# A change to a kernel

A Trainium2 kernel in raw Bass. Each change is traced through the code before it is run; then its result is given, and at the end why.

## The inputs

From the reference program:

~~~python
kernel_name = 'mk_decoder_postln_d1_seqx_r4_3c8a14'
~~~

The reference program's inputs, by name, type and shape:

~~~text
x: float32 [16, 128, 256]
ctx_1024: float32 [16, 128, 256]
L0_attn_wq: float32 [16, 256, 16]
L0_attn_bq: float32 [16, 1, 16]
L0_attn_wk: float32 [16, 256, 16]
L0_attn_bk: float32 [16, 1, 16]
L0_attn_wv: float32 [16, 256, 16]
L0_attn_bv: float32 [16, 1, 16]
L0_attn_wo: float32 [256, 256]
L0_attn_bo: float32 [256]
L0_xattn_w: float32 [256]
L0_xattn_u: float32 [256]
L0_ffn_Wg: float32 [8, 256]
L0_ffn_W1: float32 [8, 256, 1024]
L0_ffn_b1: float32 [8, 1024]
L0_ffn_W2: float32 [8, 1024, 256]
L0_ffn_b2: float32 [8, 256]
~~~

## The kernel

This version passes the check below. Parts that the changes do not touch are left out, as marked.

~~~python
import itertools
from contextlib import ExitStack
import concourse.bass as bass
from concourse import mybir
F32 = mybir.dt.float32
F32R = mybir.dt.float32r
F16 = mybir.dt.float16
BF16 = mybir.dt.bfloat16
ALU = mybir.AluOpType
ACT = mybir.ActivationFunctionType
AX_X = mybir.AxisListType.X
P = 128
EPS = 1e-5
def decoder_layer(nc, x, ctx_in, wq, wk, wv, wo, cols, bv, bo, wg, w1, b1, w2, b2, out):
    B, S, D = x.shape
    E, _, F = w1.shape
    H = 16
    DH = D // H
    C = D // P
    HC = H // C
    HQ = HC // 2
    FC = F // P
    G = FC // 2
    PAIR = 2
    NPAIR = B // PAIR
    TOK = PAIR * S
    BOTH = 2 * TOK
    VW = DH + 1
    TWO = 2 * DH
    QUADS = PAIR * C * 2
    UNITS = PAIR * C
    PW = C * F // G
    assert S == P and C == 2 and DH == 16 and BOTH == 512 and NPAIR * PAIR == B
    assert len(JOIN) == NPAIR
    VISITS = JOIN[-1] + E
    KEPT = range(E, JOIN[-2] + E)
    def active(n):
        return [p for p in range(NPAIR) if JOIN[p] <= n < JOIN[p] + E]
    def ring(n):
        return sorted(active(n), key=lambda p: p % 3)
    def units(n):
        return FC if len(active(n)) == 2 else G
    def plan():
        ups = [(n, u) for n in range(VISITS) for u in range(units(n))]
        lines, downs = [[] for _ in range(VISITS)], 0
        for g, (n, u) in enumerate(ups):
            lines[n].append(("U", n, u))
            while downs + LAG + (ups[downs][1] == 0) <= g:
                lines[n].append(("D",) + ups[downs])
                downs += 1
        return lines[:-1] + [lines[-1] + [("D",) + unit for unit in ups[downs:]]]
    ITEMS = plan()
    LINE = [item for line in ITEMS for item in line]
    LAST_DOWN = [max(i for i, (kind, m, _) in enumerate(LINE) if kind == "D" and m == n) for n in range(VISITS)]
    def table(n):
        if n == 0:
            return FREE_FIRST
        return FREE[len(active(n - 1)) - 1][len(active(n)) - 1]
    def splits(n, k):
        return [(n + d, i, q) for d, i, q in table(n).get(k, []) if n + d < VISITS and n + d not in KEPT]
    def loads(n, k):
        return [(n + d, i, q) for d, i, q in table(n).get(k, []) if n + d in KEPT]
    def up_before(i):
        return [LINE[i - 1][1:]] if i > 0 and LINE[i - 1][0] == "U" else []
    def ended(i):
        return [(n, [p for p in range(NPAIR) if n == JOIN[p] + E - 1]) for n in range(VISITS - 1) if LAST_DOWN[n] == i]
    FIRST_UNIT = list(itertools.accumulate((units(n) for n in range(VISITS)), initial=0))
    FIRST_ITEM = list(itertools.accumulate((len(line) for line in ITEMS), initial=0))
    PIECES = FIRST_PIECES + [piece for n in range(VISITS) for k in range(len(ITEMS[n])) for piece in splits(n, k)]
    EVACUATED = list(itertools.accumulate((PAIR * len(active(n)) for n in range(VISITS)), initial=0))
    def down_banks(n):
        return [n % 2] if len(active(n)) == 1 else [0, 1]
    def freed(n, a):
        users = [m for m in range(n) if down_banks(n)[a] in down_banks(m)]
        return EVACUATED[users[-1]] + PAIR * (down_banks(users[-1]).index(down_banks(n)[a]) + 1) if users else 0
    def last_reader(n, q):
        return FIRST_UNIT[n] + (q + 1) * (units(n) // G) - 1
    def places(p):
        if p == 0:
            return {}
        if p <= len(EARLY):
            return EARLY[p - 1]
        return {s: FIRST_ITEM[JOIN[p]] + at for s, at in STEADY.items()}
    AT = [places(p) for p in range(NPAIR)]
    def steps(item):
        return [(p, s) for p in range(NPAIR) for s, at in AT[p].items() if at == item]
    with ExitStack() as ctx:
        def sb(name, shape, dt=F32):
            return ctx.enter_context(nc.sbuf_tensor(name, shape, dt))
        def sem(name):
            return ctx.enter_context(nc.semaphore(name))
# ... lines 92 to 125 left out
        v_hi, v_mid, v_lo = (v_cat[:, :, :, i * VW:(i + 1) * VW] for i in range(3))
        pv_sum = sb("pv_sum", [P, 2, HC, VW])
        neg_max = sb("neg_max", [P, QUADS, HQ])
        probs = sb("probs", [P, 2, 2, HQ, S])
        pt_hi = sb("pt_hi", [P, 2, 2, HQ, S], F16)
        pt_lo = sb("pt_lo", [P, 2, 2, HQ, S], F16)
        inv_sum = sb("inv_sum", [P, UNITS, HC])
        att = sb("att", [P, PAIR, D])
        att_hi = sb("att_hi", [P, C, PAIR * S], F32R)
        att_lo = sb("att_lo", [P, C, PAIR * S], F32R)
        y1 = sb("y1", [P, PAIR, D])
        spare = sb("spare", [P, 1])
        stats = sb("stats", [P, PAIR, 6])
# ... lines 139 to 174 left out
        up_two = ctx.enter_context(nc.psum_tensor("up_ps", [P, 2, BOTH], F32))
        down_two = ctx.enter_context(nc.psum_tensor("down_ps", [P, 2, 512], F32))
        bank_two = [ctx.enter_context(nc.psum_tensor(f"bank{i}", [P, 2, 512], F32)) for i in range(2)]
# ... lines 178 to 180 left out
        def piece(w, i, q):
            if i == 0:
                return w[:].rearrange("p (c f) -> p c f", c=C)[:, :, q * F // G:(q + 1) * F // G]
            return w[:].rearrange("p (c d) -> p c d", c=FC)[:, q * FC // G:(q + 1) * FC // G, :]
        w_parts = nc.dram_tensor("w_parts", [E, 2, 2, G, P, PW], F32, kind="Internal").ap()
        def by_piece(t, i):
            return t.rearrange("p (c f) -> p c f", c=C if i == 0 else FC // G)
        def raw(m, i):
            return w_raw[:, m % RAW].rearrange("p (c f) -> p c f", c=C if i == 0 else FC // G)
        def turn_of(n):
            return n if n < E else n - len(KEPT)
        def sequence(n, i, q):
            return PIECES.index((n, i, q))
        def by_chunk(t):
            return t.rearrange("p (c n) -> p c n", c=C)
        def by_head(t):
            return t.rearrange("p (h t) -> p h t", h=HQ)
        def by_tile(t):
            return t.rearrange("p (j d) -> p j d", j=PAIR)
        def by_cjt(t):
            return t.rearrange("p (c j t) -> p c j t", c=C, j=PAIR)
# ... lines 202 to 228 left out
        max_ready = sem("max_ready")
        shifted = sem("shifted")
        probs_ready = sem("probs_ready")
        pt_ps = sem("pt_ps")
        pt_hi_ready = sem("pt_hi_ready")
        pt_ready = sem("pt_ready")
        pv_ps = sem("pv_ps")
        pv_summed = sem("pv_summed")
        inv_ready = sem("inv_ready")
        att_ready = sem("att_ready")
        att_t_ps = sem("att_t_ps")
        att_hi_ready = sem("att_hi_ready")
        att_t_ready = sem("att_t_ready")
# ... lines 242 to 292 left out
        CONSTS = 7
        def first(p):
            return p == 0
        def direct(p):
            return p < DIRECT
        def second(p):
            return p == 1
        def head_banks(p):
            if second(p):
                return down_ps[0], down_ps[1], down_ps[0], up_ps[0]
            if first(p):
                return bank[0], bank[2], bank[1], up_ps[0]
            return bank[3], bank[2], bank[1], bank[3]
        def k_chunk(p, c):
            return (bank[2], down_ps[0])[c][:, 0:TOK] if first(p) else by_chunk(head_banks(p)[1])[:, c, :]
        def q_chunk(p, c):
            return (bank[1], down_ps[1])[c][:, 0:TOK] if first(p) else by_chunk(head_banks(p)[2])[:, c, :]
        def chunk_done(p, c):
            return C * p + (c + 1 if first(p) else C)
        def back_bank(b, c):
            return by_chunk(bank[0])[:, c, :] if second(b) else bank[c][:, 0:TOK]
        def logits_bank(b):
            return bank[0] if first(b) else bank[2]
        def gate_banks(b):
            return (down_ps[1], down_ps[1]) if first(b) else (bank[1], bank[3]) if second(b) else (bank[0], bank[0])
        def score_banks(p, u):
            if first(p) and u == 1:
                return up_two, down_two
            if second(p) and u < 2:
                return bank_two[1], down_two
            return bank_two
        def by_tile_head(t, half=0):
            return t[:, :, half * 2 * S:(half + 1) * 2 * S].rearrange("p b (a t) -> p b a t", a=2)
        def half(p, u):
            return u // 3 if first(p) else u % 2
        def turned(p, u):
            return (down_ps, up_ps, up_ps, bank[2:4])[u] if first(p) else bank[2:4] if u % 2 == 0 else bank[0:2]
        def value_bank(p, u):
            return (down_ps[0], down_ps[1], bank[0], bank[1])[u] if first(p) else bank[2 - 2 * (u % 2)]
        def values_by_head(t):
            return t[:].rearrange("p j (h e) -> p j h e", h=H)
        block = ctx.enter_context(nc.Block())
        @block.sync
        def _(sp):
            def load_x(p):
                sp.wait_ge(xt_ps, p)
                sp.wait_ge(x_bo_ready, p)
                sp.dma_start(x_in[:], x[PAIR * p:PAIR * (p + 1)].rearrange("j s d -> s j d")).then_inc(x_loaded, 16)
            def load_ctx(p):
                sp.wait_ge(ctx_t_ps, p)
                sp.dma_start(ctx_sb[:], ctx_in[PAIR * p:PAIR * (p + 1)].rearrange("j s d -> s j d")).then_inc(ctx_loaded, 16)
            def load_piece(m):
                if m >= len(PIECES):
                    return
                n, i, q = PIECES[m]
                if m >= RAW:
                    before, which, part = PIECES[m - RAW]
                    sp.wait_ge((w1_ready, w2_ready)[which], G * turn_of(before) + part + 1)
                if i == 0:
                    src = w1[n % E].rearrange("(c p) f -> p c f", p=P)[:, :, q * F // G:(q + 1) * F // G]
                else:
                    src = w2[n % E].rearrange("(c p) d -> p c d", p=P)[:, q * FC // G:(q + 1) * FC // G, :]
                sp.dma_start(raw(m, i), src).then_inc(raw_loaded[m % RAW], 16)
            def keep(n, i, q):
                sp.wait_ge((w1_ready, w2_ready)[i], G * n + q + 1)
                for part, t in enumerate(((w1_hi, w1_lo), (w2_hi, w2_lo))[i]):
                    sp.dma_start(by_piece(w_parts[n, i, part, q], i), piece(t, i, q).bitcast(F32)).then_inc(kept[i][q], 16)
            def load_kept(n, i, q):
                sp.wait_ge(kept[i][q], 16 * 2 * E)
                sp.wait_ge((up_done, down_done)[i], last_reader(n - 1, q) + 1)
                for part, t in enumerate(((w1_hi, w1_lo), (w2_hi, w2_lo))[i]):
                    sp.dma_start(piece(t, i, q).bitcast(F32), by_piece(w_parts[n % E, i, part, q], i)).then_inc(kept_loaded[i][q], 16)
            def store(p):
                sp.wait_ge(out_ready, p + 1)
                sp.dma_start(out[PAIR * p:PAIR * (p + 1)].rearrange("j s d -> s j d"), acc[:, p % 2]).then_inc(stored, 16)
            sp.dma_start(x_in[:], x[0:PAIR].rearrange("j s d -> s j d")).then_inc(x_loaded, 16)
            for i in PROJECTIONS:
                sp.dma_start(projections[:, i], (wq, wk, wv, wo)[i].rearrange("(c p) d -> p c d", p=P)).then_inc(proj_loaded[i], 16)
            sp.dma_start(bqk[:], cols[:, 0:2, :]).then_inc(cols_loaded, 16)
            sp.dma_start(wu[:], cols[:, 2:4, :]).then_inc(cols_loaded, 16)
            sp.dma_start(bv_all[:], bv.rearrange("(a d) -> a d", a=1).to_broadcast([P, D])).then_inc(bv_loaded, 16)
            for m in range(3):
                load_piece(m)
            sp.dma_start(bo_all[:], bo.rearrange("(a d) -> a d", a=1).to_broadcast([P, D])).then_inc(consts_loaded, 16)
            for c in range(C):
                sp.dma_start(wg_raw[:, c, :], wg[c]).then_inc(consts_loaded, 16)
            sp.dma_start(b1_all[:], b1).then_inc(consts_loaded, 16)
            for i in range(3):
                sp.dma_start(b2_raw[i * E:(i + 1) * E], b2).then_inc(consts_loaded, 16)
            sp.dma_start(ctx_sb[:], ctx_in[0:PAIR].rearrange("j s d -> s j d")).then_inc(ctx_loaded, 16)
            for m in range(3, RAW - 4):
                load_piece(m)
            sp.wait_ge(proj_ready, 4)
            for m in range(RAW - 4, RAW):
                load_piece(m)
            load_x(1)
            for m in range(len(FIRST_PIECES)):
                load_piece(m + RAW)
            for first_piece in FIRST_PIECES:
                keep(*first_piece)
            load_ctx(1)
            for n in range(VISITS):
                for k in range(len(ITEMS[n])):
                    for visit, i, q in splits(n, k):
                        load_piece(sequence(visit, i, q) + RAW)
                    for visit, i, q in splits(n, k):
                        if visit < E:
                            keep(visit, i, q)
                    for visit, i, q in loads(n, k):
                        load_kept(visit, i, q)
# ... lines 403 to 412 left out
            store(NPAIR - 1)
            sp.wait_ge(stored, 16 * NPAIR)
        @block.tensor
        def _(pe):
            def product(ps, hi, lo, rhs_hi, rhs_lo, first=True, last=True):
                nc.tensor.matmul(ps, hi, rhs_hi, start=first, stop=False)
                nc.tensor.matmul(ps, hi, rhs_lo, start=False, stop=False)
                return nc.tensor.matmul(ps, lo, rhs_hi, start=False, stop=last)
            def project(ps, which, c):
                for kc in range(C):
                    cols = slice(c * P, (c + 1) * P)
                    mm = product(ps, proj_hi[:, which, kc, cols], proj_lo[:, which, kc, cols],
                                 xt_hi[:, kc, :], xt_lo[:, kc, :], kc == 0, kc == C - 1)
                return mm
            def project_rows(ps, which, j, rows_hi, rows_lo):
                for kc in range(C):
                    rows = slice(j * S, (j + 1) * S)
                    mm = product(ps, rows_hi[:, kc, rows], rows_lo[:, kc, rows],
                                 proj_hi[:, which, kc, :], proj_lo[:, which, kc, :], kc == 0, kc == C - 1)
                return mm
            def turn(dst, src):
                for c in range(C):
                    for j in range(PAIR):
                        mm = nc.tensor.transpose(dst[:, c, j * S:(j + 1) * S], src[:, j, c * P:(c + 1) * P], ident[:])
                return mm
            def scores(p, u):
                c, j = divmod(u, PAIR)
                rows = slice(j * S, (j + 1) * S)
                if j == 0:
                    pe.wait_ge(kd_ready, C * p + c + 1)
                    pe.wait_ge(q_ready, chunk_done(p, c))
                if u == 2 and not first(p):
                    pe.wait_ge(att_ready, UNITS * p + 2)
                    if second(p - 1):
                        pe.wait_ge(x2_biased, p)
                if first(p) and u == 1:
                    pe.wait_ge(k_rest_ready, C)
                    pe.wait_ge(q_ready, C)
                    pe.wait_ge(v_step, 1)
                if first(p) and u == 2:
                    pe.wait_ge(probs_ready, 2)
                for last, (q, k) in enumerate(((q_hi, 0), (q_hi, 1), (q_lo, 0))):
                    for r in range(HC // 2):
                        at = slice(r * TWO, (r + 1) * TWO)
                        mm = nc.tensor.matmul(by_tile_head(score_banks(p, u)[r // 2], half(p, u))[:, r % 2], q[at, c, rows],
                                              kd[at, k, c, :, rows], start=last == 0, stop=last == 2)
                        if last == 2 and r % 2:
                            mm.then_inc(scores_ps, 1)
            def turn_probs(p, u):
                if first(p) and u == 0:
                    pe.wait_ge(probs_ready, 4)
                if first(p) and u == 2:
                    pe.wait_ge(pt_ready, 4)
                if first(p) and u == 3:
                    pe.wait_ge(probs_ready, QUADS)
                if not first(p) and u % 2 == 0:
                    if direct(p):
                        pe.wait_ge(probs_ready, QUADS * p + 2 * u + 4)
                    else:
                        pe.wait_ge(shifted, QUADS * (p - DIRECT) + 2 * u + 4)
                if second(p) and u == 1:
                    pe.wait_ge(route_step, 1)
                for i in range(2):
                    g = 2 * u + i
                    pe.wait_ge(probs_ready, QUADS * p + (g + 1))
                    for h in range(HQ):
                        mm = nc.tensor.transpose(by_head(turned(p, u)[i])[:, h, :], probs[:, u % 2, i, h, :], ident[:])
                    mm.then_inc(pt_ps, 1)
            def weigh_values(p, u):
                c, j = divmod(u, PAIR)
                if u == 0:
                    pe.wait_ge(v_step, 5 * (p + 1))
                if first(p) and u >= 2:
                    pe.wait_ge(probs_ready, QUADS)
                for i in range(2):
                    pe.wait_ge(pt_ready, QUADS * p + (2 * u + i + 1))
                    for h in range(HQ):
                        slot = i * HQ + h
                        ps = value_bank(p, u)[:, slot * 3 * VW:(slot + 1) * 3 * VW]
                        head = c * HC + i * HQ + h
                        hi, lo = pt_hi[:, u % 2, i, h, :], pt_lo[:, u % 2, i, h, :]
                        nc.tensor.matmul(ps, hi, v_cat[:, j, head, :], start=True, stop=False, skip_group_check=True)
                        mm = nc.tensor.matmul(ps[:, 0:2 * VW], lo, v_cat[:, j, head, 0:2 * VW], start=False, stop=True,
                                              skip_group_check=True)
                    mm.then_inc(pv_ps, 1)
            def attend(p, s):
                x_ps, k_bank, q_bank, v_bank = head_banks(p)
                if s == X:
                    pe.wait_ge(x_loaded, 16 * (p + 1))
                    if second(p):
                        pe.wait_ge(att_ready, 1)
                    if p > 1:
                        pe.wait_ge(y1_sum, p)
# ... lines 506 to 526 left out
                        pe.wait_ge(route_step, 5 * (p - 1) + 1)
                    if p > 2:
                        pe.wait_ge(x2_biased, p)
                for u in range(UNITS):
                    if s == SCORES[u]:
                        scores(p, u)
                    if s == TURN[u]:
                        turn_probs(p, u)
                    if s == VALUES[u]:
                        weigh_values(p, u)
                if s == ATT:
                    pe.wait_ge(att_ready, UNITS * (p + 1))
                    turn(by_chunk(bank[2]), att).then_inc(att_t_ps, 1)
                if s == WO:
# ... lines 541 to 557 left out
            def route(b, part):
# ... lines 559 to 574 left out
                            nc.tensor.matmul(ps, x2t_hi[:, kc, b % 3, rows], wg_both[:, kc].rearrange("p k e -> p (k e)"),
                                             start=kc == 0, stop=False, skip_group_check=True)
                            mm = nc.tensor.matmul(ps[:, 0:E], x2t_lo[:, kc, b % 3, rows], wg_both[:, kc, 0, :],
                                                  start=False, stop=kc == C - 1, skip_group_check=True)
                    mm.then_inc(logits_ps, 1)
                if part == 4:
                    pe.wait_ge(gate_all_ready, b + 1)
                    for t in range(PAIR):
                        mm = nc.tensor.transpose(gate_banks(b)[0][0:3 * E, t * S:(t + 1) * S],
                                                 gate_all[:, t].rearrange("p k e -> p (k e)").bitcast(F32), ident[:])
                    mm.then_inc(gate_t_ps, 1)
                if part == 5:
                    pe.wait_ge(gate_t_ready, b + 1)
# ... lines 588 to 592 left out
            def tokens(t, kc, n):
                at = [p % 3 for p in ring(n)]
                if len(at) == 1:
                    return t[:, kc, at[0], :]
                return t[:, kc, at[0]:at[1] + 1:at[1] - at[0], :]
            def weights(n, i, q):
                if n in KEPT:
                    pe.wait_ge(kept_loaded[i][q], 16 * 2 * (n - E + 1))
                else:
                    pe.wait_ge((w1_ready, w2_ready)[i], G * turn_of(n) + q + 1)
# ... lines 603 to 655 left out
            def idle_ones(times):
                for _ in range(times):
                    nc.tensor.matmul(bank[1][:, 0:S], ones[:], ones[:], start=True, stop=True)
            def idle_products(ps, times):
                for _ in range(times):
                    nc.tensor.matmul(ps, proj_hi[:, 0, 0, 0:P], proj_hi[:, 0].rearrange("p c d -> p (c d)"), start=True, stop=True)
# ... lines 662 to 694 left out
        def _(act):
            def copy_k(p, c):
                act.wait_ge(k_ps, chunk_done(p, c))
                nc.scalar.activation(k_both[:, 0, c, :].bitcast(F32R), k_chunk(p, c), ACT.Identity, bias=bqk[:, 1, c:c + 1]).then_inc(k_hi_ready, 1)
            def copy_q(p, c):
                act.wait_ge(q_ps, chunk_done(p, c))
                nc.scalar.activation(q_hi[:, c, :], q_chunk(p, c), ACT.Identity, bias=bq_scaled[:, c:c + 1]).then_inc(q_hi_ready, 1)
            def attend(p, s):
                x_ps = head_banks(p)[0]
                if s == X:
                    act.wait_ge(xt_ps, p + 1)
                    nc.scalar.activation(xt_hi[:], by_chunk(x_ps), ACT.Copy).then_inc(xt_hi_ready, 1)
                for c in range(C):
                    if s == K_COPY:
# ... lines 709 to 711 left out
                    if s == DIAGONAL[c] and second(p):
                        act.wait_ge(k_rest_ready, C * (p + 1))
                        for a in range(2):
                            i = nc.scalar.activation(kd[:, :, c, a, :], k_both[:, :, c, :], ACT.Copy, scale=parity[:, a:a + 1])
                        i.then_inc(kd_ready, 1)
                for u in range(UNITS):
                    if s == EXPS[u] and direct(p):
                        for i in range(2):
                            g = 2 * u + i
                            act.wait_ge(max_ready, QUADS * p + g + (1 if u % 2 or first(p) and u == 0 else 3))
                            if u >= 2:
                                act.wait_ge(pt_ps, QUADS * p + (g - 3))
                            for h in range(HQ):
                                a = nc.scalar.activation(probs[:, u % 2, i, h, :], by_tile_head(score_banks(p, u)[i], half(p, u))[:, h // 2, h % 2],
                                                         ACT.Exp, bias=neg_max[:, g, h:h + 1])
                            a.then_inc(probs_ready, 1)
                    if s == EXPS[u] and not direct(p):
                        for i in range(2):
                            act.wait_ge(shifted, QUADS * (p - DIRECT) + (2 * u + i + 1))
                            nc.scalar.activation(probs[:, u % 2, i], probs[:, u % 2, i], ACT.Exp).then_inc(probs_ready, 1)
                    if s == TURN[u]:
                        for i in range(2):
                            g = 2 * u + i
                            act.wait_ge(pt_ps, QUADS * p + (g + 1))
                            if u > 1:
                                act.wait_ge(pv_ps, QUADS * p + (g - 3))
                            nc.scalar.activation(pt_hi[:, u % 2, i], by_head(turned(p, u)[i]), ACT.Copy).then_inc(pt_hi_ready, 1)
                if s == ATT:
                    act.wait_ge(att_t_ps, p + 1)
                    nc.scalar.activation(att_hi[:], by_chunk(bank[2]), ACT.Copy).then_inc(att_hi_ready, 1)
                if s == CTX:
                    act.wait_ge(ctx_t_ps, p + 1)
                    nc.scalar.activation(ctx_t[:], by_cjt(bank[1]), ACT.Copy).then_inc(ctx_t_ready, 1)
                if s == XEXP:
                    act.wait_ge(y1t_ps, p + 1)
                    k = by_cjt(bank[0])
                    nc.scalar.activation(inc_b[:, :, :, 2:S], k[:, :, :, 1:S - 1], ACT.Exp, scale=-1.0).then_inc(exp_minus_ready, 1)
# ... lines 749 to 752 left out
            def route(b, part):
                if part == 0:
                    if second(b):
                        act.wait_ge(x2t_ps, C * (b + 1))
                        nc.scalar.activation(x2t_hi[:, :, b % 3, :], by_chunk(bank[0]), ACT.Copy).then_inc(x2t_hi_ready, C)
                    for c in range(0 if second(b) else C):
                        act.wait_ge(x2t_ps, C * b + (c + 1))
                        nc.scalar.activation(x2t_hi[:, c, b % 3, :], bank[c][:, 0:TOK], ACT.Copy).then_inc(x2t_hi_ready, 1)
                if part == 3:
                    act.wait_ge(route_step, 5 * b + 3)
                    nc.scalar.activation(route_exps[:], logits[:], ACT.Exp).then_inc(route_exp, 1)
                if part == 4:
                    act.wait_ge(gate_t_ps, b + 1)
                    nc.scalar.activation(gate_t[:], gate_banks(b)[0][0:3 * E, 0:TOK], ACT.Copy).then_inc(gate_t_ready, 1)
            def hidden_hi(n, u):
                unit = FIRST_UNIT[n] + u
                act.wait_ge(gelu_done, unit + 1)
                if unit >= HALF:
                    act.wait_ge(down_done, unit - HALF + 1)
                nc.scalar.activation(h_hi[:, unit % HALF, :], h_all[:, unit % HALL, :], ACT.Copy).then_inc(h_hi_ready, 1)
            def hidden(n, u):
                unit, e = FIRST_UNIT[n] + u, n % E
                act.wait_ge(up_done, unit + 1)
                if unit >= HALL:
                    act.wait_ge(h_ready, unit - HALL + 1)
                for k in range(FC // units(n)):
                    col, wide = e * FC + u * FC // units(n) + k, BOTH * units(n) // FC
                    a = nc.scalar.activation(h_all[:, unit % HALL, k * wide:(k + 1) * wide],
                                             up_ps[unit % 2][:, k * wide:(k + 1) * wide],
                                             ACT.Gelu_apprx_tanh, bias=b1_all[:, col:col + 1])
                a.then_inc(gelu_done, 1)
            def split_hi(n, i, q):
                m = sequence(n, i, q)
                act.wait_ge(raw_loaded[m % RAW], 16 * (m // RAW + 1))
                if i == 1 and n > 0:
                    act.wait_ge(down_done, last_reader(n - 1, q) + 1)
                if 0 < n < E:
                    act.wait_ge(kept[i][q], 16 * 2 * n)
                nc.scalar.activation(piece((w1_hi, w2_hi)[i], i, q), raw(m, i), ACT.Copy)\
                    .then_inc((w1_hi_ready, w2_hi_ready)[i], 1)
            def split_projection(i):
                act.wait_ge(proj_loaded[i], 16)
                nc.scalar.activation(proj_hi[:, i], projections[:, i], ACT.Copy, scale=PROJ_SCALE[i]).then_inc(proj_hi_ready, 1)
# ... lines 796 to 850 left out
        def _(dve):
            def low(dst, src, hi):
                return nc.vector.tensor_tensor(dst, src, hi.bitcast(F32), ALU.subtract)
            def moments_of(src, which, step, base):
                tiles = len(src)
                for j in range(tiles):
                    i = nc.vector.bn_stats(stats[:, j, :], src[j])
                i.then_inc(step, 1)
                dve.wait_ge(step, 2 * base + 1)
                for j in range(tiles):
                    i = nc.vector.bn_aggr(moments[:, which, j, :], stats[:, j, :])
                i.then_inc(step, 1)
            def norm(src, dst, which, rstd_done, base):
                dve.wait_ge(rstd_done, base + 1)
                for j in range(len(src)):
                    i = nc.vector.tensor_scalar(dst[j], src[j], moments[:, which, j, 0:1], rstd[:, which, j:j + 1],
                                                ALU.subtract, ALU.mult)
                return i
            def rest(dst, src, bias, hi):
                return nc.vector.scalar_tensor_tensor(out=dst, in0=src, scalar=bias, in1=hi.bitcast(F32), op0=ALU.add, op1=ALU.subtract)
            def low_k(p, c):
                dve.wait_ge(k_hi_ready, chunk_done(p, c))
                rest(k_both[:, 1, c, :], k_chunk(p, c), bqk[:, 1, c:c + 1], k_both[:, 0, c, :]).then_inc(k_rest_ready, 1)
            def low_q(p, c):
                dve.wait_ge(q_hi_ready, chunk_done(p, c))
                rest(q_lo[:, c, :], q_chunk(p, c), bq_scaled[:, c:c + 1], q_hi[:, c, :]).then_inc(q_ready, 1)
            def diagonal(p, c):
                dve.wait_ge(k_rest_ready, C * p + c + 1)
                for a in range(2):
                    i = nc.vector.tensor_scalar(kd[:, :, c, a, :], k_both[:, :, c, :], parity[:, a:a + 1], None, ALU.mult)
                i.then_inc(kd_ready, 1)
            def scan(i, state, inc):
                for c in range(C):
                    for j in range(PAIR):
                        o = nc.vector.tensor_tensor_scan(state[:, c, j, :], decay_row[:, i, c, :], inc[:, c, j, :],
                                                         0.0, ALU.mult, ALU.add)
                return o
            def attend(p, s):
# ... lines 889 to 906 left out
                for u in range(UNITS):
                    c, j = divmod(u, PAIR)
                    if s == SHIFT[u]:
                        for i in range(2):
                            g = 2 * u + i
                            dve.wait_ge(scores_ps, QUADS * p + (g + 1 if first(p) and u < 2 else 4 * (u // 2) + 4))
                            nc.vector.tensor_reduce(neg_max[:, g, :].rearrange("p (b a) -> p b a", b=2),
                                                    by_tile_head(score_banks(p, u)[i], half(p, u)), AX_X, ALU.max, negate=True).then_inc(max_ready, 1)
                        for i in range(0 if direct(p) else 2):
                            g = 2 * u + i
                            dve.wait_ge(max_ready, QUADS * p + (g + 1))
                            if u >= 2:
                                dve.wait_ge(pt_ps, QUADS * p + (g - 3))
                            nc.vector.tensor_tensor(probs[:, u % 2, i].rearrange("p (b a) t -> p b a t", b=2),
                                                    by_tile_head(score_banks(p, u)[i], half(p, u)),
                                                    neg_max[:, g, :].rearrange("p (b a o) -> p b a o", b=2, o=1).to_broadcast([P, 2, 2, S]),
                                                    ALU.add).then_inc(shifted, 1)
                    if s == TURN[u]:
                        for i in range(2):
                            g = 2 * u + i
                            dve.wait_ge(pt_hi_ready, QUADS * p + (g + 1))
                            nc.vector.tensor_tensor(pt_lo[:, u % 2, i], by_head(turned(p, u)[i]), pt_hi[:, u % 2, i], ALU.subtract)\
                                .then_inc(pt_ready, 1)
                    if s == VALUES[u]:
                        dve.wait_ge(pv_ps, QUADS * p + (2 * u + 2))
                        parts = value_bank(p, u)[:, 0:HC * 3 * VW].rearrange("p (h k e) -> p h e k", h=HC, k=3)
                        rows = pv_sum[:, u % 2]
                        nc.vector.tensor_reduce(rows, parts, AX_X, ALU.add).then_inc(pv_summed, 1)
                        dve.wait_ge(pv_summed, UNITS * p + (u + 1))
                        nc.vector.reciprocal(inv_sum[:, u, :], rows[:, :, DH]).then_inc(inv_ready, 1)
                        dve.wait_ge(inv_ready, UNITS * p + (u + 1))
                        nc.vector.tensor_tensor(att[:, j, c * P:(c + 1) * P].rearrange("p (h e) -> p h e", h=HC), rows[:, :, 0:DH],
                                                inv_sum[:, u, :].rearrange("p (h a) -> p h a", a=1).to_broadcast([P, HC, DH]),
                                                ALU.mult).then_inc(att_ready, 1)
                if s == ATT:
                    dve.wait_ge(att_hi_ready, p + 1)
# ... lines 943 to 984 left out
            def over_experts(v):
                return v[:].rearrange("p (t a) -> p t a", a=1).to_broadcast([P, PAIR, E])
# ... lines 987 to 1019 left out
            def hidden_lo(n, u):
                unit = FIRST_UNIT[n] + u
                dve.wait_ge(h_hi_ready, unit + 1)
                low(h_lo[:, unit % HALF, :], h_all[:, unit % HALL, :], h_hi[:, unit % HALF, :]).then_inc(h_ready, 1)
            def add_expert(n):
                dve.wait_ge(down_done, FIRST_UNIT[n + 1])
                for a, p in enumerate(ring(n)):
                    if n == JOIN[p]:
                        dve.wait_ge(x2_biased, p + 1)
                        if p >= 2:
                            dve.wait_ge(stored, 16 * (p - 1))
                    for t in range(PAIR):
                        nc.vector.scalar_tensor_tensor(out=acc[:, p % 2, t, :], in0=by_tile(down_ps[down_banks(n)[a]])[:, t, :],
                                                       scalar=gate[:, p % 3, t, n % E:n % E + 1],
                                                       in1=x2_all[:, p % 2, t, :] if n == JOIN[p] else acc[:, p % 2, t, :],
                                                       op0=ALU.mult, op1=ALU.add).then_inc(added, 1)
            def split_lo(n, i, q):
                m = sequence(n, i, q)
                dve.wait_ge((w1_hi_ready, w2_hi_ready)[i], G * turn_of(n) + q + 1)
                low(piece((w1_lo, w2_lo)[i], i, q), raw(m, i), piece((w1_hi, w2_hi)[i], i, q))\
                    .then_inc((w1_ready, w2_ready)[i], 1)
            def finish(p, part):
                tiles = [acc[:, p % 2, t] for t in range(PAIR)]
                if part == 0:
                    dve.wait_ge(added, EVACUATED[JOIN[p] + E])
                    moments_of(tiles, 2, ln3_step, p)
                else:
                    norm(tiles, tiles, 2, ln3_rstd, p).then_inc(out_ready, 1)
            def split_projection(i):
                dve.wait_ge(proj_hi_ready, PROJECTIONS.index(i) + 1)
                nc.vector.scalar_tensor_tensor(out=proj_lo[:, i], in0=projections[:, i], scalar=PROJ_SCALE[i],
                                               in1=proj_hi[:, i].bitcast(F32), op0=ALU.mult, op1=ALU.subtract).then_inc(proj_ready, 1)
# ... lines 1052 to 1104 left out
        def _(pool):
            def root(which, tiles, step, eps_done, rstd_done, base):
                pool.wait_ge(step, 2 * base + 2)
                nc.gpsimd.tensor_tensor(var_eps[:, which, 0:tiles], moments[:, which, 0:tiles, 1], eps_row[:, 0:tiles],
                                        ALU.add).then_inc(eps_done, 1)
                pool.wait_ge(eps_done, base + 1)
                nc.gpsimd.tensor_tensor(rstd[:, which, 0:tiles], var_eps[:, which, 0:tiles], power[:, 0:tiles],
                                        ALU.pow).then_inc(rstd_done, 1)
# ... lines 1113 to 1135 left out
            def split_lo(n, i, q):
                m = sequence(n, i, q)
                pool.wait_ge((w1_hi_ready, w2_hi_ready)[i], G * n + q + 1)
                nc.gpsimd.tensor_tensor(piece((w1_lo, w2_lo)[i], i, q), raw(m, i), piece((w1_hi, w2_hi)[i], i, q).bitcast(F32),
                                        ALU.subtract).then_inc((w1_ready, w2_ready)[i], 1)
            def finish(b):
                root(2, PAIR, ln3_step, ln3_eps, ln3_rstd, b)
# ... lines 1143 to 1174 left out
 R_TURN, R_LOGITS, R_MAX, R_GATE, R_GATE_T, R_BIAS, K_LOW_1, Q_LOW_1) = range(53)
DIAGONAL = (DIAG_0, DIAG_1)
SCORES, SHIFT = (S_0, S_1, S_2, S_3), (M_0, M_1, M_2, M_3)
EXPS, TURN, VALUES = (E_0, E_1, E_2, E_3), (T_0, T_1, T_2, T_3), (W_0, W_1, W_2, W_3)
RECUR = (REC_0, REC_1, REC_2, REC_3)
BY_TABLE = (E_0, E_1, E_2, E_3, XEXP, R_GATE)
ROUTE = (R_TURN, R_LOGITS, R_MAX, R_GATE, R_GATE_T, R_BIAS)
JOIN = (0, 5, 9, 13, 17, 21, 25, 29)
STEADY = {X: -66, X_LOW: -65, X_BIAS: -65, QK: -63, K_COPY: -63, Q_COPY: -63, K_LOW: -62, DIAG_0: -62, Q_LOW: -61, V: -60,
          V_ADD: -59, V_SPLIT: -58, S_0: -57, M_0: -57, S_1: -57, M_1: -57, DIAG_1: -53, E_0: -52, E_1: -52, T_0: -49, T_1: -48, W_0: -45, W_1: -43,
          S_2: -41, M_2: -41, S_3: -41, M_3: -41, E_2: -36, E_3: -36, T_2: -33, T_3: -32, W_2: -29, W_3: -27,
          ATT: -24, CTX: -23, WO: -21, NORM1: -19, Y1: -18, XEXP: -18, REC_0: -18, REC_1: -16, REC_2: -14, REC_3: -13,
          BACK: -9, NORM2: -7, R_TURN: -5, R_LOGITS: -3, R_MAX: -2, R_GATE: 0, R_GATE_T: 3, R_BIAS: 5}
EARLY = [
    {E_0: 3, E_1: 3, X_BIAS: 6, T_0: 7, T_1: 8, W_0: 10, W_1: 11, S_2: 13, M_2: 13, S_3: 13, M_3: 13, E_2: 15, E_3: 15, T_2: 17, T_3: 18, W_2: 20, W_3: 21,
     ATT: 22, CTX: 22, WO: 23, NORM1: 25, Y1: 26, XEXP: 26, REC_0: 27, REC_1: 28, REC_2: 29, REC_3: 29, BACK: 31, NORM2: 32, R_TURN: 34,
     R_LOGITS: 36, R_MAX: 37, R_GATE: 41, R_GATE_T: 50, R_BIAS: 51},
    {X: 25, X_LOW: 26, X_BIAS: 27, QK: 29, K_COPY: 29, Q_COPY: 29, K_LOW: 30, Q_LOW: 32, DIAG_0: 33, V: 32, V_ADD: 35, V_SPLIT: 36,
     S_0: 38, M_0: 38, S_1: 38, M_1: 38, DIAG_1: 40, E_0: 41, E_1: 41, T_0: 44, T_1: 45, W_0: 48, W_1: 49, S_2: 53, M_2: 53, S_3: 53, M_3: 53, E_2: 57, E_3: 57,
     T_2: 60, T_3: 61, W_2: 64, W_3: 65, ATT: 68, CTX: 69, WO: 71, NORM1: 73, Y1: 76, XEXP: 76, REC_0: 76, REC_1: 77, REC_2: 79,
     REC_3: 80, BACK: 84, NORM2: 85, R_TURN: 87, R_LOGITS: 89, R_MAX: 90, R_GATE: 91, R_GATE_T: 95, R_BIAS: 97}]
LAG = 3
HALL, HALF, RAW = 3, 4, 12
NORM3_AFTER, STORE_AFTER = 3, 5
FIRST_PIECES = [(0, 0, 0), (0, 0, 1), (0, 0, 2), (0, 0, 3), (0, 1, 0), (0, 1, 1), (0, 1, 2)]
FREE_FIRST = {0: [(0, 1, 3)], 1: [(1, 0, 0)], 2: [(1, 0, 1)], 3: [(1, 0, 2)]}
FREE = [[{0: [(0, 0, 3)], 1: [(1, 0, 0)], 2: [(0, 1, 0)], 3: [(0, 1, 1)], 4: [(1, 0, 1)], 5: [(0, 1, 2)], 6: [(1, 0, 2)],
# ... lines 1202 to 1207 left out
FIRST_PE = ([(0, s) for s in (X, QK, V, S_0, S_1, S_2, S_3, T_0, T_1, W_0, T_2, W_1, T_3, W_2)]
            + [(1, X), (0, W_3), (0, ATT), (0, CTX), (0, WO), (1, QK), (0, Y1), (1, V), (0, BACK), (1, S_0), (1, S_1), (0, R_TURN)])
FIRST_ACT = ([(0, s) for s in (K_COPY, V, E_0, E_1, T_0, E_2, T_1, E_3, T_2, T_3)]
             + [(1, X), (0, ATT), (0, CTX), (1, K_COPY), (0, XEXP), (1, Q_COPY), (1, DIAG_0), (1, DIAG_1), (0, R_TURN)])
FIRST_DVE = ([(0, s) for s in (K_LOW, DIAG_0, Q_LOW, K_LOW_1, Q_LOW_1, DIAG_1, V_ADD, M_0, M_1, M_2, M_3, T_0, T_1, W_0, W_1, T_2, T_3, W_2)]
             + [(0, W_3), (1, X_LOW), (0, ATT), (0, WO), (0, NORM1), (1, K_LOW), (0, REC_0), (0, REC_1), (0, REC_2), (0, REC_3), (1, V_ADD),
                (0, BACK), (1, Q_LOW), (0, NORM2), (0, R_TURN), (1, M_0), (1, M_1)])
FIRST_POOL = [(0, V_SPLIT), (0, X_BIAS), (0, WO), (0, BACK), (1, V_SPLIT)]
FIRST_ROUTE = {0: [1], 1: [2], 3: [3], 8: [4], 10: [5]}
FIRST_SPLIT = {(0, V): [(0, 0), (0, 1), (0, 2)], (0, E_1): [(0, 3), (1, 0)], (0, CTX): [(1, 1), (1, 2)]}
FIRST_SPLIT_LOW = {(0, X_BIAS): [(0, 0), (0, 1), (0, 2), (0, 3), (1, 0), (1, 1), (1, 2)]}
SETUP_AT = ATT
DIRECT = 1
PROJECTIONS = (1, 0, 2, 3)
PROJ_SCALE = (0.25, 1.0, 1.0, 1.0)
MASKS = 6
DVE_SETUP = 4
def kernel(**inputs):
# ... lines 1226 to 1229 left out
    D = a["x"].shape[2]
    E, F = a["ffn_b1"].shape
# ... lines 1232 to 1244 left out
    for name, v in laid.items():
        arrays[f"in_{name}_dram"] = _np.ascontiguousarray(v)
        args.append(nc.dram_tensor(f"in_{name}_dram", v.shape, mybir.dt.from_np(v.dtype), kind="ExternalInput").ap())
    out = nc.dram_tensor("out_dram", a["x"].shape, F32, kind="ExternalOutput").ap()
# ... lines 1249 to 1251 left out
~~~

## The check

Each version is built for the chip and then run in the instruction-level simulator with its race detector on. The run must end, and the outputs must be finite and agree with the reference within bounds. A version can fail by a data race, a semaphore race, a deadlock, NaN or inf, wrong values, a read of memory that it has not written, or a refusal by the build. The simulator fills memory that was never written with NaN and refuses most reads of bytes that still belong to an earlier tile.

## Change 1, to the kernel above

~~~diff
--- before.py
+++ after.py
@@ -129,6 +129,8 @@
         probs = sb("probs", [P, 2, 2, HQ, S])
         pt_hi = sb("pt_hi", [P, 2, 2, HQ, S], F16)
         pt_lo = sb("pt_lo", [P, 2, 2, HQ, S], F16)
+        p_hi = sb("p_hi", [P, 2, 2, HQ, S], F16)
+        p_lo = sb("p_lo", [P, 2, 2, HQ, S], F16)
         inv_sum = sb("inv_sum", [P, UNITS, HC])
         att = sb("att", [P, PAIR, D])
         att_hi = sb("att_hi", [P, C, PAIR * S], F32R)
@@ -232,6 +234,9 @@
         pt_ps = sem("pt_ps")
         pt_hi_ready = sem("pt_hi_ready")
         pt_ready = sem("pt_ready")
+        p_hi_ready = sem("p_hi_ready")
+        p_lo_ready = sem("p_lo_ready")
+        pt_loaded = [sem(f"pt_loaded{i}") for i in range(2)]
         pv_ps = sem("pv_ps")
         pv_summed = sem("pv_summed")
         inv_ready = sem("inv_ready")
@@ -297,6 +302,10 @@
             return p < DIRECT
         def second(p):
             return p == 1
+        def by_dma(p):
+            return p >= 2
+        def turns(p):
+            return UNITS * (p - 2)
         def head_banks(p):
             if second(p):
                 return down_ps[0], down_ps[1], down_ps[0], up_ps[0]
@@ -362,6 +371,15 @@
                 sp.wait_ge((up_done, down_done)[i], last_reader(n - 1, q) + 1)
                 for part, t in enumerate(((w1_hi, w1_lo), (w2_hi, w2_lo))[i]):
                     sp.dma_start(piece(t, i, q).bitcast(F32), by_piece(w_parts[n % E, i, part, q], i)).then_inc(kept_loaded[i][q], 16)
+            def turn_probs(p, u):
+                if u >= 2:
+                    sp.wait_ge(pv_ps, QUADS * p + 2 * (u - 1))
+                sp.wait_ge(p_hi_ready, turns(p) + u + 1)
+                sp.dma_start_transpose(pt_hi[:, u % 2].rearrange("p i h t -> p (i h) t"),
+                                       p_hi[:, u % 2].rearrange("p i h t -> p (i h t)")).then_inc(pt_loaded[u % 2], 16)
+                sp.wait_ge(p_lo_ready, turns(p) + u + 1)
+                sp.dma_start_transpose(pt_lo[:, u % 2].rearrange("p i h t -> p (i h) t"),
+                                       p_lo[:, u % 2].rearrange("p i h t -> p (i h t)")).then_inc(pt_loaded[u % 2], 16)
             def store(p):
                 sp.wait_ge(out_ready, p + 1)
                 sp.dma_start(out[PAIR * p:PAIR * (p + 1)].rearrange("j s d -> s j d"), acc[:, p % 2]).then_inc(stored, 16)
@@ -393,6 +411,9 @@
             load_ctx(1)
             for n in range(VISITS):
                 for k in range(len(ITEMS[n])):
+                    for p, s in steps(FIRST_ITEM[n] + k):
+                        if s in TURN and by_dma(p):
+                            turn_probs(p, TURN.index(s))
                     for visit, i, q in splits(n, k):
                         load_piece(sequence(visit, i, q) + RAW)
                     for visit, i, q in splits(n, k):
@@ -441,8 +462,11 @@
                 if j == 0:
                     pe.wait_ge(kd_ready, C * p + c + 1)
                     pe.wait_ge(q_ready, chunk_done(p, c))
+                if u == 2 and second(p):
+                    pe.wait_ge(att_ready, UNITS * p + 2)
+                if u == 2 and by_dma(p):
+                    pe.wait_ge(shifted, QUADS * (p - DIRECT) + 4)
                 if u == 2 and not first(p):
-                    pe.wait_ge(att_ready, UNITS * p + 2)
                     if second(p - 1):
                         pe.wait_ge(x2_biased, p)
                 if first(p) and u == 1:
@@ -484,8 +508,15 @@
                     pe.wait_ge(v_step, 5 * (p + 1))
                 if first(p) and u >= 2:
                     pe.wait_ge(probs_ready, QUADS)
+                if by_dma(p):
+                    if u == 0:
+                        pe.wait_ge(shifted, QUADS * (p - DIRECT + 1))
+                    if u >= 2:
+                        pe.wait_ge(att_ready, UNITS * p + (u - 1))
+                    pe.wait_ge(pt_loaded[u % 2], 32 * ((turns(p) + u) // 2 + 1))
                 for i in range(2):
-                    pe.wait_ge(pt_ready, QUADS * p + (2 * u + i + 1))
+                    if not by_dma(p):
+                        pe.wait_ge(pt_ready, QUADS * p + (2 * u + i + 1))
                     for h in range(HQ):
                         slot = i * HQ + h
                         ps = value_bank(p, u)[:, slot * 3 * VW:(slot + 1) * 3 * VW]
@@ -530,7 +561,7 @@
                 for u in range(UNITS):
                     if s == SCORES[u]:
                         scores(p, u)
-                    if s == TURN[u]:
+                    if s == TURN[u] and not by_dma(p):
                         turn_probs(p, u)
                     if s == VALUES[u]:
                         weigh_values(p, u)
@@ -578,6 +609,8 @@
                                                   start=False, stop=kc == C - 1, skip_group_check=True)
                     mm.then_inc(logits_ps, 1)
                 if part == 4:
+                    if second(b):
+                        pe.wait_ge(shifted, QUADS * (b + 1 - DIRECT) + 4)
                     pe.wait_ge(gate_all_ready, b + 1)
                     for t in range(PAIR):
                         mm = nc.tensor.transpose(gate_banks(b)[0][0:3 * E, t * S:(t + 1) * S],
@@ -729,7 +762,13 @@
                         for i in range(2):
                             act.wait_ge(shifted, QUADS * (p - DIRECT) + (2 * u + i + 1))
                             nc.scalar.activation(probs[:, u % 2, i], probs[:, u % 2, i], ACT.Exp).then_inc(probs_ready, 1)
-                    if s == TURN[u]:
+                    if s == TURN[u] and by_dma(p):
+                        for i in range(2):
+                            act.wait_ge(probs_ready, QUADS * p + (2 * u + i + 1))
+                        if turns(p) + u > 1:
+                            act.wait_ge(pt_loaded[u % 2], 32 * ((turns(p) + u) // 2))
+                        nc.scalar.activation(p_hi[:, u % 2], probs[:, u % 2], ACT.Copy).then_inc(p_hi_ready, 1)
+                    if s == TURN[u] and not by_dma(p):
                         for i in range(2):
                             g = 2 * u + i
                             act.wait_ge(pt_ps, QUADS * p + (g + 1))
@@ -915,13 +954,18 @@
                         for i in range(0 if direct(p) else 2):
                             g = 2 * u + i
                             dve.wait_ge(max_ready, QUADS * p + (g + 1))
-                            if u >= 2:
+                            if u >= 2 and not by_dma(p):
                                 dve.wait_ge(pt_ps, QUADS * p + (g - 3))
+                            if u >= 2 and by_dma(p):
+                                dve.wait_ge(p_lo_ready, turns(p) + u - 1)
                             nc.vector.tensor_tensor(probs[:, u % 2, i].rearrange("p (b a) t -> p b a t", b=2),
                                                     by_tile_head(score_banks(p, u)[i], half(p, u)),
                                                     neg_max[:, g, :].rearrange("p (b a o) -> p b a o", b=2, o=1).to_broadcast([P, 2, 2, S]),
                                                     ALU.add).then_inc(shifted, 1)
-                    if s == TURN[u]:
+                    if s == TURN[u] and by_dma(p):
+                        dve.wait_ge(p_hi_ready, turns(p) + u + 1)
+                        nc.vector.tensor_tensor(p_lo[:, u % 2], probs[:, u % 2], p_hi[:, u % 2], ALU.subtract).then_inc(p_lo_ready, 1)
+                    if s == TURN[u] and not by_dma(p):
                         for i in range(2):
                             g = 2 * u + i
                             dve.wait_ge(pt_hi_ready, QUADS * p + (g + 1))
@@ -1181,17 +1225,17 @@
 ROUTE = (R_TURN, R_LOGITS, R_MAX, R_GATE, R_GATE_T, R_BIAS)
 JOIN = (0, 5, 9, 13, 17, 21, 25, 29)
 STEADY = {X: -66, X_LOW: -65, X_BIAS: -65, QK: -63, K_COPY: -63, Q_COPY: -63, K_LOW: -62, DIAG_0: -62, Q_LOW: -61, V: -60,
-          V_ADD: -59, V_SPLIT: -58, S_0: -57, M_0: -57, S_1: -57, M_1: -57, DIAG_1: -53, E_0: -52, E_1: -52, T_0: -49, T_1: -48, W_0: -45, W_1: -43,
-          S_2: -41, M_2: -41, S_3: -41, M_3: -41, E_2: -36, E_3: -36, T_2: -33, T_3: -32, W_2: -29, W_3: -27,
+          V_ADD: -59, V_SPLIT: -58, S_0: -57, M_0: -57, S_1: -57, M_1: -57, DIAG_1: -53, E_0: -52, E_1: -52, T_0: -50, T_1: -48,
+          S_2: -43, S_3: -43, M_2: -42, M_3: -41, E_2: -38, E_3: -38, T_2: -36, W_0: -36, W_1: -35, T_3: -34, W_2: -30, W_3: -27,
           ATT: -24, CTX: -23, WO: -21, NORM1: -19, Y1: -18, XEXP: -18, REC_0: -18, REC_1: -16, REC_2: -14, REC_3: -13,
           BACK: -9, NORM2: -7, R_TURN: -5, R_LOGITS: -3, R_MAX: -2, R_GATE: 0, R_GATE_T: 3, R_BIAS: 5}
 EARLY = [
     {E_0: 3, E_1: 3, X_BIAS: 6, T_0: 7, T_1: 8, W_0: 10, W_1: 11, S_2: 13, M_2: 13, S_3: 13, M_3: 13, E_2: 15, E_3: 15, T_2: 17, T_3: 18, W_2: 20, W_3: 21,
      ATT: 22, CTX: 22, WO: 23, NORM1: 25, Y1: 26, XEXP: 26, REC_0: 27, REC_1: 28, REC_2: 29, REC_3: 29, BACK: 31, NORM2: 32, R_TURN: 34,
-     R_LOGITS: 36, R_MAX: 37, R_GATE: 41, R_GATE_T: 50, R_BIAS: 51},
+     R_LOGITS: 36, R_MAX: 37, R_GATE: 41, R_GATE_T: 45, R_BIAS: 47},
     {X: 25, X_LOW: 26, X_BIAS: 27, QK: 29, K_COPY: 29, Q_COPY: 29, K_LOW: 30, Q_LOW: 32, DIAG_0: 33, V: 32, V_ADD: 35, V_SPLIT: 36,
-     S_0: 38, M_0: 38, S_1: 38, M_1: 38, DIAG_1: 40, E_0: 41, E_1: 41, T_0: 44, T_1: 45, W_0: 48, W_1: 49, S_2: 53, M_2: 53, S_3: 53, M_3: 53, E_2: 57, E_3: 57,
-     T_2: 60, T_3: 61, W_2: 64, W_3: 65, ATT: 68, CTX: 69, WO: 71, NORM1: 73, Y1: 76, XEXP: 76, REC_0: 76, REC_1: 77, REC_2: 79,
+     S_0: 38, M_0: 38, S_1: 38, M_1: 38, DIAG_1: 40, E_0: 41, E_1: 41, T_0: 43, T_1: 45, S_2: 49, M_2: 49, S_3: 49, M_3: 50, W_0: 54, E_2: 54, E_3: 54, W_1: 55, T_2: 56,
+     T_3: 58, W_2: 62, W_3: 65, ATT: 68, CTX: 69, WO: 71, NORM1: 73, Y1: 76, XEXP: 76, REC_0: 76, REC_1: 77, REC_2: 79,
      REC_3: 80, BACK: 84, NORM2: 85, R_TURN: 87, R_LOGITS: 89, R_MAX: 90, R_GATE: 91, R_GATE_T: 95, R_BIAS: 97}]
 LAG = 3
 HALL, HALF, RAW = 3, 4, 12
~~~

### Trace

1. The diff, hunk by hunk.
- `p_hi`, `p_lo`: new F16 SBUF tensors `[P, 2, 2, HQ, S]`.
- Semaphores `p_hi_ready`, `p_lo_ready`, `pt_loaded[0..1]`.
- `by_dma(p)` is p >= 2; `turns(p)` is 4(p-2).
- SP `turn_probs`: two DMA transposes per u into `pt_hi[:, u % 2]` and `pt_lo[:, u % 2]`, called at TURN items.
- PE `scores`: at u == 2, p >= 2 waits on `shifted` instead of `att_ready`.
- PE `weigh_values`: waits on `shifted`, `att_ready` and `pt_loaded` for p >= 2; `pt_ready` only for p < 2.
- PE transposes are skipped for p >= 2. Route part 4 of b = 1 gains a `shifted` wait.
- ACT writes `p_hi`, DVE writes `p_lo`; the DVE shift waits on `p_lo_ready` in place of `pt_ps`.
- STEADY and EARLY move T, W, S, M, E, and for p = 1 R_GATE_T and R_BIAS.

2. Constants. C = 2, H = 16, HC = 8, HQ = 4, QUADS = 8, UNITS = 4. Each new tensor takes 2·2·4·128·2 = 4096 bytes per partition, 8 KiB together. The full SBUF total cannot be formed because allocations are left out. Four more semaphores are small against the 256 on the core, of which some are reserved.

3. Are the transposes legal? The source view is `[128, 1024]` F16, the destination `[128, 8, 128]` F16 in SBUF. The Trainium skill (DMA: Bandwidth & Descriptors) asks for HWDGE, a 2-byte dtype, partitions in a multiple of 16, an SBUF destination and no accumulate. SP is HWDGE and the operands match. Block g = (i h) of 128 columns should become `out[t, g, row]`, the layout `weigh_values` reads as `pt_hi[:, u % 2, i, h, :]`. The printed code cannot confirm the builder's block order, but the shapes fit that natural reading.

4. Could two transposes corrupt each other? The same page makes a stream the transposes issued from one engine, and forbids overlap between streams. All printed transposes come from `sp`, so hi and lo are one stream. Ordinary loads beside them need nothing.

5. `pt_loaded`, p = 2 (turns 0). u = 0: both DMAs take `pt_loaded[0]` to 32; PE waits 32·(0//2+1) = 32. u = 1: slot 1, wait 32. u = 2: wait 32·2 = 64. u = 3: 64. p = 3, u = 0: turns 4, 32·3 = 96. p = 7, u = 3: turns 20, 23//2 = 11, 32·12 = 384, and slot 1 has had 12 uses. Two DMAs share one semaphore, but every wait asks for the sum of all issued so far. Can a third be in flight before that wait? ACT's `act.wait_ge(pt_loaded[u % 2], 32 * ((turns(p) + u) // 2))` precedes the next `p_hi_ready`, which SP needs. No partial count can satisfy a wait.

6. Reuse of `p_hi` and `p_lo`. p = 2, u = 2: ACT waits `pt_loaded[0]` >= 32, so both slot-0 reads have finished before it writes `p_hi[:, 0]`. DVE writes `p_lo[:, 0]` after `p_hi_ready` >= 3, which carries that wait. For u = 0 and 1 of p = 2 there is no earlier user, matching the `> 1` guard.

7. Reuse of `pt_hi` and `pt_lo`. For u = 2, SP waits `pv_ps` >= 8p+2, both increments of unit 0; for u = 3, 8p+4. With u = 0 of p = 3 there is no such wait: is PE's read in (2, 2) still open? `p_hi_ready` 5 follows `probs_ready`, which follows `shifted` of p = 3. DVE issued that after VALUES of p = 2, where `dve.wait_ge(pv_ps, ...)` passed for that unit. At p = 2 the old readers are units 2 and 3 of p = 1, waited for at items 20 and 21, before M_0 at 38. These are semaphore chains.

8. `probs`. E writes it, then ACT waits `probs_ready` 8p+2u+1 and +2 before reading, so its own write is complete. DVE reads it after `p_hi_ready`. The u = 2 shift overwrites slot 0 after `p_lo_ready` >= turns+1, which closes both readers. The u = 3 shift waits turns+2. For the next pair's u = 0, DVE has already passed `p_hi_ready` for the preceding T_2, and between its own read and the write it waits for `max_ready`, raised by a later DVE instruction, which covers that read.

9. PSUM under the new order. Scores of u = 0, 1 fill column halves in banks 0–3. Scores of u = 2 reuse half 0 after `shifted` 8(p-1)+4, covering g = 0..3; every neg_max read precedes its shift, with `max_ready` waited. Unit 3 uses half 1 under the same wait.

10. Unit 0 of values goes to `bank[2]`, unit 1 to `bank[0]`. Both lie over scores of u = 2, 3. PE first waits `shifted` >= 8p, all eight shifts of pair p; for p = 2 that is 16. ACT reads `probs`, not PSUM, for p >= 1, so no reader remains. Unit 2 waits `att_ready` 4p+1 and unit 3 waits 4p+2, exactly the previous occupants of those banks. ATT still waits 4(p+1).

11. Route of b = 1 now has its gate transpose at 45 in `bank[1]` and part 5 at 47 with `bank[3]`, after p = 2's scores at 38. The new wait is `shifted` >= 8·(1+1-1)+4 = 12; pair 2's first four shifts bring it from 8 to 12. S_2 of p = 2 at 49 waits `x2_biased` >= 2, from R_BIAS at 47. The collision closes at both ends.

12. Deadlock: item order for p = 2. T_0 43, T_1 45, S_2/S_3 49, M_2 49, M_3 50, W_0/E_2/E_3 54, W_1 55, T_2 56, T_3 58, W_2 62, W_3 65. SP at 56 needs W_0 (54); W_0 needs M_3 (50) and T_0's DMA. M_2 needs `p_lo_ready` from 43. Every edge points backwards.

13. Steady: T_2 and W_0 share item -36. SP waits for `pv_ps` of W_0. PE W_0 needs `shifted` (M_3, -41) and the T_0 DMA (-50), not T_2. DVE meets T_2 first, waiting ACT's `p_hi_ready`, which needs E_2 (-38) and `pt_loaded` from T_0. T_3 (-34) needs W_1 (-35). No cycle.

14. SP now blocks ahead of `load_piece` and `load_kept` at the same item. Raw pieces run 12 ahead. In the printed FREE row, a same-visit split such as `2: [(0, 1, 0)]` comes before its down units, which trail by LAG = 3. A TURN wait needs progress only to its own item. The remaining FREE rows are unseen.

15. Removed increments: `pt_ps`, `pt_hi_ready` and `pt_ready` stop after p = 1. Printed waits on them are guarded by `direct(p)` or `not by_dma(p)`. Parts of attend and the engine bodies are left out, so no more can be claimed there.

16. Numerics and operands. `p_hi` is probs rounded to F16, and `p_lo` the remainder; transposing afterwards gives the same split as before. The DVE subtraction takes F32 and F16 SBUF inputs, with no PSUM operand.

17. Forecast: the checked paths all close, so a pass is expected. The riskiest new access is the DMA write to `pt_hi[:, 0]` for a new pair, closed through `p_hi_ready`, `shifted` and the earlier `pv_ps` wait on DVE. Remaining risk lies in the transpose's builder rules, the SBUF total and unseen waits on the stopped semaphores.

Verdict before the run: it passes the check (chance of passing: 72 in 100).

### Result

The version passed the check. It also gave the right result on a Trainium2 chip.

## Why change 1 passed

A near version failed with a semaphore race:

~~~text
SemaphoreRace: PE (I-2836) waits for semaphore $138 pt_loaded >= 32, which can be met by SP (I-335) (incremented it to 16), SP (I-337) (incremented it to 32) and also by SP (I-349) (incremented it to 48), SP (I-351) (incremented it to 64): on hardware the wait may pass after either.
~~~

From that version to this one:

~~~diff
--- before.py
+++ after.py
@@ -237,5 +237,5 @@
         p_hi_ready = sem("p_hi_ready")
         p_lo_ready = sem("p_lo_ready")
-        pt_loaded = sem("pt_loaded")
+        pt_loaded = [sem(f"pt_loaded{i}") for i in range(2)]
         pv_ps = sem("pv_ps")
         pv_summed = sem("pv_summed")
@@ -377,8 +377,8 @@
                 sp.wait_ge(p_hi_ready, turns(p) + u + 1)
                 sp.dma_start_transpose(pt_hi[:, u % 2].rearrange("p i h t -> p (i h) t"),
-                                       p_hi[:, u % 2].rearrange("p i h t -> p (i h t)")).then_inc(pt_loaded, 16)
+                                       p_hi[:, u % 2].rearrange("p i h t -> p (i h t)")).then_inc(pt_loaded[u % 2], 16)
                 sp.wait_ge(p_lo_ready, turns(p) + u + 1)
                 sp.dma_start_transpose(pt_lo[:, u % 2].rearrange("p i h t -> p (i h) t"),
-                                       p_lo[:, u % 2].rearrange("p i h t -> p (i h t)")).then_inc(pt_loaded, 16)
+                                       p_lo[:, u % 2].rearrange("p i h t -> p (i h t)")).then_inc(pt_loaded[u % 2], 16)
             def store(p):
                 sp.wait_ge(out_ready, p + 1)
@@ -514,5 +514,5 @@
                     if u >= 2:
                         pe.wait_ge(att_ready, UNITS * p + (u - 1))
-                    pe.wait_ge(pt_loaded, 32 * (turns(p) + u + 1))
+                    pe.wait_ge(pt_loaded[u % 2], 32 * ((turns(p) + u) // 2 + 1))
                 for i in range(2):
                     if not by_dma(p):
@@ -767,5 +767,5 @@
                             act.wait_ge(probs_ready, QUADS * p + (2 * u + i + 1))
                         if turns(p) + u > 1:
-                            act.wait_ge(pt_loaded, 32 * (turns(p) + u - 1))
+                            act.wait_ge(pt_loaded[u % 2], 32 * ((turns(p) + u) // 2))
                         nc.scalar.activation(p_hi[:, u % 2], probs[:, u % 2], ACT.Copy).then_inc(p_hi_ready, 1)
                     if s == TURN[u] and not by_dma(p):
~~~

The easiest place to break is the handover from the DMA transposes to PE. Units 0 and 1 of a pair fill different slots, and SP issues unit 1 with no wait on PE: `if u >= 2` skips its `pv_ps` wait, and ACT's guard `turns(p) + u > 1` is off for the first two. All four transposes can therefore be outstanding before PE tests unit 0. With one shared `pt_loaded`, the wait for 32 could be met by SP (I-335)/(I-337) or by (I-349)/(I-351), likely unit 0 and unit 1, as the message says. The Trainium skill (DMA: Bandwidth & Descriptors) gives the rule: engines of one DMA finish independently, so a later DMA's increments can fill an earlier one's count; one semaphore per in-flight slot.

Here `.then_inc(pt_loaded[u % 2], 16)` separates them. In a slot, both transposes of a unit give 32, and PE waits for `32 * ((turns(p) + u) // 2 + 1)`: 32, 64, up to 384. The slot's next transpose needs `p_hi_ready`, which ACT raises only after `pt_loaded[u % 2]` reached the previous total. SP's `pv_ps` wait puts unit 2 after PE's unit 0 and unit 3 after unit 1. Across pairs, DVE's `pv_ps` wait in VALUES comes before the next shifts.

The trace in hindsight. The forecast was right. Step 5 decided it: slot totals of 32, 64, 96 and 384, and ACT's wait ahead of the slot's next transposes. Step 7 adds the order after PE's reads, which step 5 alone leaves open.

The recounts hold: 4096 bytes per tensor, `shifted` 12 for the route of b = 1, 16 for values of p = 2, `att_ready` 4p+1 and 4p+2. Step 3's block order was a natural reading rather than a printed rule; the correct result settles it. Step 11's use of `bank[3]` in part 5, step 14's remaining FREE rows and step 15's engine bodies rest on left-out lines. The pass settles the SBUF total, the transpose's build rules and the feared waits on stopped semaphores.

To carry over. When DMAs feed a two-slot buffer and the second slot's DMAs can be issued before the consumer tests the first and before the first slot's DMAs have landed, check that each slot has its own semaphore, that each wait asks for the slot's full total, and that the slot's next DMA is ordered after that wait or after the increments it counts.
